# A change to a kernel

A Trainium2 kernel in raw Bass. Each change is traced through the code before it is run; then its result is given, and at the end why.

## The inputs

From the reference program:

~~~python
kernel_name = 'mk_gnn_preln_d2_gnn_r8_e4c010'
~~~

The reference program's inputs, by name, type and shape:

~~~text
x: float32 [2500, 256]
src: int32 [40000]
dst: int32 [40000]
edge_attr_128: float32 [40000, 128]
edge_attr_64: float32 [40000, 64]
L0_gnn_W1: float32 [256, 256]
L0_gnn_att_src1: float32 [4, 64]
L0_gnn_att_dst1: float32 [4, 64]
L0_gnn_b1: float32 [256]
L0_gnn_W2: float32 [256, 256]
L0_gnn_att_src2: float32 [1, 256]
L0_gnn_att_dst2: float32 [1, 256]
L0_gnn_b2: float32 [256]
L1_gnn_W_node: float32 [256, 128]
L1_gnn_b_node: float32 [128]
L1_gnn_W_edge: float32 [128, 128]
L1_gnn_b_edge: float32 [128]
L1_gnn_W_dist: float32 [64, 128]
L1_gnn_b_dist: float32 [128]
L1_gnn_W_comb: float32 [256, 256]
~~~

## The kernel

This version passes the check below. Parts that the changes do not touch are left out, as marked.

~~~python
from contextlib import ExitStack
import concourse.bass as bass
from concourse import mybir
FP32 = mybir.dt.float32
BF16 = mybir.dt.bfloat16
FP8 = mybir.dt.float8e4
U8 = mybir.dt.uint8
I32 = mybir.dt.int32
ALU = mybir.AluOpType
ACT = mybir.ActivationFunctionType
AX_X = mybir.AxisListType.X
P = 128
N, E = 2500, 40000
D = 256
HID = 128
DE, DC = 128, 64
NT = (N + P - 1) // P
NPAD = NT * P
NLAST = N - (NT - 1) * P
TE = 128
ET = (E + TE - 1) // TE
LAST_EDGES = E - (ET - 1) * TE
ER = P
EC = 320
EP = ER * EC
ETP = EP // TE
FULL_ROWS = E // EC
HALF = 64
HALVES = 2 * EC // HALF
KEYS = 4
KEY_ROWS = ETP // KEYS
FULL_KEY_ROWS = (ET - 1) // KEYS
PAD_NODE = NPAD - 1
PAIRS = (ET + 1) // 2
TILES = 2 * PAIRS
# ... lines 36 to 42 stand in the diff
RING = BATCHES * TURN
LANDING = 32
BEHIND = 24
# ... lines 46 to 51 left out
assert all(p * BY_RING[0] >> BY_RING[1] == p // RING and p * BY_MSG[0] >> BY_MSG[1] == p // MSG_RING
# ... lines 53 to 55 left out
GROUP = 4
PAIR = 2
PER_ITER = 2 * GROUP
assert PER_ITER == TURN
FIRST_PART = 160
ATTRS = 2 * 2 * GROUP * 128
NOW_A, NOW_B = 44, 46
NB = 25
NA = N // NB
HOT = NB + NA
# ... lines 66 to 78 left out
def bcast(ap, dims):
    return bass.AP(tensor=ap.tensor, offset=ap.offset, ap=[ap.ap[0], *dims])
# ... lines 81 to 90 left out
class Room:
    def __init__(self, flat):
        self.flat, self.at = flat, 0
        self.size = flat.ap[-1][1]
    def take(self, rows, shape, dt=FP32):
        n = 1
        for d in shape:
            n *= d
        words = -(-n * (1 if dt in (U8, FP8) else 2 if dt == BF16 else 4) // 4)
        assert self.at + words <= self.size, (self.at, words, self.size)
        ap = self.flat[0:rows, self.at:self.at + words]
        self.at += words
        if dt != FP32:
            ap = ap.bitcast(dt)[:, 0:n]
        if len(shape) > 1:
            names = [f"d{i}" for i in range(len(shape))]
            ap = ap.rearrange(f"p ({' '.join(names)}) -> p {' '.join(names)}", **dict(zip(names[1:], shape[1:])))
        return ap
class Kernel:
    def __init__(self, nc, ctx):
        self.nc, self.ctx = nc, ctx
        self.sems = []
    def sb(self, name, shape, dt=FP32, ctx=None):
# ... lines 114 to 116 left out
    def sem(self, name):
        self.sems.append(self.nc.alloc_semaphore(name=name))
        return self.sems[-1]
# ... lines 120 to 128 left out
    k.ident = k.sb("ident", [P, P])
# ... lines 130 to 132 left out
    k.hot = k.sb("hot", [P, EP], U8)
# ... lines 134 to 141 left out
    k.slot = k.sb("slot", [1, STEPS // LIST, LOAD], I32)
# ... lines 143 to 154 left out
    k.w_edge_comb = k.sb("w_edge_comb", [DE, D])
    k.w_comb1 = k.sb("w_comb1", [HID, D])
    k.w_dist = k.sb("w_dist_ext", [DC + 1, HID])
    k.bias3 = k.sb("bias3", [DC + 1, D], BF16)
    k.ones3 = k.sb("ones3", [DC + 1, P], BF16)
    k.ring = k.sb("ring", [P, 2 * RING * ROW])
    k.work = k.sb("work", [P, 3900])
    k.step_ex = k.sb("step_ex", [TE, ETP * 4])
    k.bank = [k.ps(f"bank{i}", [P, 512]) for i in range(8)]
class Rows:
    def __init__(self, k, name, width):
        self.width = width
        self.ring = k.ring[:, 0:2 * RING * width].rearrange("p (s c) -> p s c", c=width)
        self.pairs = k.ring[:, 0:2 * RING * width].rearrange("p (s c) -> p s c", c=2 * width)
        self.landing = [k.sem(f"{name}landing{n}") for n in range(LANDING)]
        self.landed = k.sem(name + "landed")
# ... lines 171 to 181 left out
def prepare_edges(k, block, room, src, dst):
# ... lines 183 to 212 left out
    rows = room.take(P, [NT, TE], I32)
# ... lines 214 to 299 left out
    def _(sp):
# ... lines 301 to 329 left out
        for width, at in ((8, k.spread[4]), (2, k.spread[1])):
            sp.dma_start(at.rearrange("(p j) c -> p (j c)", p=ER).rearrange("p (n j) -> p n j", j=EC),
                         bcast(zeros, [[0, width], [1, EC]])).then_inc(k.zero_out, 16)
        sp.dma_start(k.parts_dram[ET * P:TILES * P, 0:EC], zeros).then_inc(k.zero_out, 16)
        sp.dma_start(k.parts_dram[ET * P:TILES * P, EC:D + HID], zeros[:, 0:D + HID - EC]).then_inc(k.zero_out, 16)
# ... lines 335 to 379 left out
    def early_tables(dve):
# ... lines 381 to 385 left out
        dve.tensor_scalar(k.minus_key[:, :], k.hot_key[:, :], -1.0, None, ALU.mult).then_inc(k.key_ready, 1)
# ... lines 387 to 412 left out
    def _(dve):
# ... lines 414 to 433 left out
        dve.scalar_tensor_tensor(src_f[:, 1, :], src_q, -float(NB), src_i, ALU.mult, ALU.add).then_inc(ab_ready, 1)
# ... lines 435 to 450 left out
    def beside(dve, v):
# ... lines 452 to 465 left out
        elif v == 4:
            link(dve.tensor_reduce(rowflag[:, 1:2], k.stop[:, 1:1 + EC], AX_X, ALU.min))
            dve.tensor_copy(rowflag4, bcast(rowflag, [[1, 2], [0, 4]])).then_inc(flag_ready, 1)
# ... lines 469 to 505 left out
    def find_starts(dve, part):
# ... lines 507 to 512 left out
        elif part == 2:
# ... lines 514 to 517 left out
            dve.scalar_tensor_tensor(k.start_at[:, :], has, float(SKIP), start, ALU.mult, ALU.add).then_inc(k.start_ready, 1)
# ... lines 519 to 522 left out
def at_least(eng, sem, value):
    if not isinstance(value, int) or value > 0:
        eng.wait_ge(sem, value)
def rolled(eng, n, body, by=1):
    body(0)
    if by > 1:
        rounds = (n - 2) // by
        with eng.Fori(0, rounds) as r:
            for i in range(by):
                body(by * r + i + 1)
        for it in range(by * rounds + 1, n):
            body(it)
        return
    with eng.Fori(1, n - 1) as it:
        body(it)
    body(n - 1)
# ... lines 539 to 548 left out
    for it in range(ROLLED, TURNS):
        body(it, it % BATCHES)
def still(v, n):
    return not isinstance(v, int) or v < n
# ... lines 553 to 555 left out
def load_weights(k, block, room, x, w1, att_s1, att_d1, b1, w2, att_s2, att_d2, b2, w_node, b_node, w_edge, b_edge,
                 w_dist, b_dist, w_comb):
    H = att_s1.shape[0]
# ... lines 559 to 568 left out
    preset = k.sem("w_preset")
    w1_in = k.sem("w1_in")
    loaded = k.sem("w_loaded")
    turned = k.sem("w_turned")
    turned_out = k.sem("w_turned_out")
    folded = k.sem("w_folded")
    dve_chain = k.sem("w_chain")
    k.x_in = [k.sem(f"x_in{i}") for i in range(NT // GROUP)]
# ... lines 577 to 581 left out
    def _(act):
        act.wait_ge(preset, 1)
# ... lines 584 to 590 left out
        for n in range(NT // GROUP):
            first, whole = GROUP * n, min(GROUP, NT - 1 - GROUP * n)
            act.dma_start(k.x[:, first:first + whole, :],
                          x[first * P:(first + whole) * P, :].rearrange("(i p) c -> p i c", p=P)
                          ).then_inc(k.x_in[n], 16)
        act.dma_start(k.x[0:NLAST, NT - 1, :], x[(NT - 1) * P:N, :]).then_inc(k.x_in[NT // GROUP - 1], 16)
    def other_weights(act):
# ... lines 598 to 603 left out
        act.dma_start(k.bn[:, :], everywhere(b_node, HID)).then_inc(loaded, 16)
        act.dma_start(k.w_dist[DC:DC + 1, :], b_dist.rearrange("(a n) -> a n", a=1)).then_inc(loaded, 16)
# ... lines 606 to 608 left out
        act.dma_start(k.w_comb1[:, :], w_comb[0:HID, :]).then_inc(loaded, 16)
        act.dma_start(wc2, w_comb[HID:2 * HID, :]).then_inc(loaded, 16)
        act.dma_start(we, w_edge).then_inc(loaded, 16)
        act.dma_start(k.w_dist[0:DC, :], w_dist).then_inc(loaded, 16)
    @block.vector
    def _(dve):
        link = chain(dve, dve_chain)
        links.append(link)
        dve.memset(k.x[:, NT - 1, :], 0.0).then_inc(preset, 1)
# ... lines 618 to 632 left out
    def fold_tensor(pe):
        pe.wait_ge(loaded, 16 * 14)
        pe.transpose(pt, we, k.ident[:, :]).then_inc(turned, 1)
        pe.wait_ge(turned_out, 1)
        pe.matmul(pw, wet, wc2, start=True, stop=True)
        pe.matmul(pb[0:DC + 1, :], bcast(be, [[0, DC + 1]]), wc2, start=True, stop=True).then_inc(folded, 1)
    def fold_vector(dve):
# ... lines 640 to 645 left out
        dve.wait_ge(turned, 1)
        dve.tensor_copy(wet, pt).then_inc(turned_out, 1)
# ... lines 648 to 657 left out
def project_nodes(k, name, block, room, x_in, sums_in, w, heads, table_dram, bias, bias_set=None, x_ready=None,
# ... lines 659 to 661 left out
    table = k.nodes[:, :, 0:cols]
# ... lines 663 to 671 left out
    ps_t = [k.bank[i][:, 0:2 * P].rearrange("p (c n) -> p c n", n=P) for i in range(2)]
# ... lines 673 to 687 left out
    AT_ONCE = 4
    groups = NT // AT_ONCE
    links = []
    def prepare(dve, g):
        for v in range(AT_ONCE * g, AT_ONCE * (g + 1)):
            if x_ready and v % AT_ONCE == 0:
                dve.wait_ge(x_ready[g], 32 if g == groups - 1 else 16)
            if sums_in:
                dve.wait_ge(scaled, v + 1)
            dve.bn_stats(stats[:, v, :], x_in[:, v, :]).then_inc(stat_chain, 1)
# ... lines 698 to 729 left out
    def _(act):
# ... lines 731 to 734 left out
        def body(it):
            for t in range(AT_ONCE):
                v, s = AT_ONCE * it + t, t % 2
                if v + 1 < NT:
                    relu(v + 1, 1 - s)
                act.wait_ge(h_turned, v + 1)
                at_least(act, projected, v - 1)
                act.activation(ht[:, s, :, :], ps_t[s], ACT.Copy).then_inc(ht_ready, 1)
# ... lines 743 to 747 left out
        def body_sums(it):
            for t in range(AT_ONCE):
# ... lines 750 to 753 left out
                act.activation(ht[:, s, 1, :], ps_t[s][:, 1, :], ACT.Relu, bias=k.b1[:, 1:2]).then_inc(ht_ready, 1)
# ... lines 755 to 771 left out
    def _(pe):
        def turn(v, s):
            pe.wait_ge(h_ready, v + 1)
            at_least(pe, ht_ready, v - 1)
            for c in range(2):
                last = pe.transpose(ps_t[s][:, c, :], h[:, s, c * P:(c + 1) * P], k.ident[:, :])
            last.then_inc(h_turned, 1)
# ... lines 779 to 787 left out
        def body(it):
            if middle and it == 2:
                middle(pe)
            for t in range(AT_ONCE):
                v, s = AT_ONCE * it + t, t % 2
                if not isinstance(v, int) or v + 1 < NT:
                    turn(v + 1, 1 - s)
                project(v, s)
# ... lines 796 to 801 left out
    def _(dve):
# ... lines 803 to 808 left out
        def scale(v, s):
# ... lines 810 to 812 left out
            dve.tensor_tensor(h[:, s, :].rearrange("p (h c) -> p h c", h=sums_in), sums,
                              bcast(inv[:, tile, :].rearrange("p a c -> p (a c)"), [[1, sums_in], [0, D // sums_in]]),
                              ALU.mult).then_inc(h_ready, 1)
        if bias_set:
            dve.wait_ge(bias_set, 2)
        if not norm:
            link(dve.reciprocal(inv, x_in.rearrange("p i (h c) -> p i h c", h=sums_in)[:, :, :, D // sums_in]))
            scale(0, 0)
            scale(1, 1)
        def body(it):
            for t in range(AT_ONCE):
                v, s = AT_ONCE * it + t, t % 2
                if not norm and (not isinstance(v, int) or v + 2 < NT):
                    scale(v + 2, s)
                keep(v, s)
                if beside:
                    beside(dve, v)
        if norm:
# ... lines 831 to 833 left out
            for g in range(2, groups):
# ... lines 835 to 837 left out
            for g in range(groups):
                if 0 < g < groups - 1:
                    finish(dve, g + 1)
                body(g)
        else:
            rolled(dve, groups, body)
    return out_ready, alpha_out, stored, 16 * (NT // CH)
def edge_weights(k, name, H, block, room, alpha, table, step_ex, table_dram, rows, gathered, spread_out, attributes,
                 out_ready, alpha_out, stored, all_stored, compare_rest=None, fold=None):
    W = 2 * H
# ... lines 848 to 853 stand in the diff
    ex_rows = k.dram(name + "ex_rows", [ETP, H, TE])
    turns = room.take(P, [2, H * EC])
    sparse = turns.rearrange("p a n -> p (a n)").rearrange("p (j c) -> p j c", c=W)
# ... lines 857 to 859 left out
    parts = room.take(HOT, [3, H, NB], BF16)
# ... lines 861 to 868 left out
    if H == 1:
        start_row_i, start_row = room.take(P, [NT], I32), room.take(P, [NT])
        start_at_row, no_edges = room.take(P, [NT]), room.take(P, [NT])
        row_nodes = room.take(ER, [NT, P])
        ident_b = room.take(P, [P], BF16)
    hot = k.hot[:, :].bitcast(FP8)
    pick = [k.bank[4 + i][:, 0:G * H * NB].rearrange("p (g h b) -> p g h b", g=G, h=H) for i in range(PICKS)]
    F = turns[:, 0, :].rearrange("p (h j) -> p h j", h=H)
    max_rows = turns[:, 1, :].rearrange("p (j h) -> p j h", h=H)
# ... lines 878 to 880 left out
    as_t = free_x[:, (NT - 1) * D - ATTRS:(NT - 1) * D - ATTRS + H * EC].rearrange("p (h j) -> p h j", h=H)
    by_tile = H > 1
    ex_v = (turns.rearrange("p a n -> p (a n)")[0:KEY_ROWS, 0:KEYS * H * TE].rearrange("p (c h q) -> p c h q", c=KEYS, h=H)
            if by_tile else
            free_x[0:VP, H * EC:H * EC + VC * 2 * TE].rearrange("p (c n q) -> p c n q", c=VC, n=2))
    if H == 1:
        at = 1024
        node_rows = free_x[:, at:at + NT * P // 2].bitcast(BF16).rearrange("p (i r) -> p i r", i=NT)
# ... lines 889 to 895 stand in the diff
    ex_ps = ([k.bank[h][:, 0:ETP].rearrange("p (r c) -> p r c", c=KEYS) for h in range(H)] if by_tile else
             [k.bank[0][:, 0:STEPS * 2].rearrange("p (c v n) -> p c v n", c=VC, n=2)])
    def sem(n):
        return k.sem(name + n)
    tab_preset, tab_in, split, rows_read, summed = (sem("tab_preset"), sem("tab_in"), sem("split"), sem("rows_read"),
                                                    sem("summed"))
    first_in, sparse_in = sem("first_in"), sem("sparse_in")
    local_ready, turned, turned_used = sem("local_ready"), sem("turned"), sem("turned_used")
# ... lines 904 to 907 left out
    ex_out, ex_in, ex_turned, dve_chain = sem("ex_out"), sem("ex_in"), sem("ex_turned"), sem("chain")
    if H == 1:
        places_ready, rows_marked, rows_turned = sem("places_ready"), sem("rows_marked"), sem("rows_turned")
        rows_kept, node_picked, node_masked = sem("rows_kept"), sem("node_picked"), sem("node_masked")
    k.ex_used = sem("ex_used")
    def store_halves(eng, n):
        row, at = n // (HALVES // 2), n % (HALVES // 2) * HALF
        tiles = ex_rows.rearrange("(s c) h q -> c s h q", c=HALVES // 2)[n // 2]
        eng.dma_start(tiles[:, :, n % 2 * HALF:(n % 2 + 1) * HALF], ex[row:ER:2, :, at:at + HALF]).then_inc(ex_out, 16)
    @block.sync
    def _(sp):
        sp.wait_ge(alpha_out, 16)
        sp.wait_ge(tab_preset, 1)
        sp.dma_start(tab[NB:HOT, :, :], alpha_dram[0:N, :].rearrange("(a b) h -> a b h", b=NB)).then_inc(tab_in, 16)
        sp.wait_ge(spread_out, 16 * NT)
        sp.dma_start(sparse, spread.rearrange("(p j) c -> p j c", j=EC)).then_inc(sparse_in, 16)
# ... lines 924 to 929 stand in the diff
        if by_tile:
# ... lines 931 to 939 stand in the diff
            pool.iota(places.bitcast(I32), [[1, EC]], base=0, channel_multiplier=0).then_inc(places_ready, 1)
        pool.wait_ge(stored, all_stored)
        if compare_rest:
            pool.wait_ge(k.tile_src_ready, 1)
        for v in range(gathered):
# ... lines 945 to 950 left out
            rows.gather(k, pool, table_dram, v)
        if by_tile:
# ... lines 953 to 958 left out
        if not by_tile:
# ... lines 960 to 966 left out
    def _(act):
        if not by_tile:
            for n in range(NT // 4):
                act.wait_ge(rows_turned, n + 1)
                act.activation(row_nodes[:, 4 * n:4 * n + 4, :], ps_rows[n], ACT.Copy).then_inc(rows_kept, 1)
        act.wait_ge(score_ready, 1)
        act.activation(ex, score, ACT.Exp).then_inc(ex_ready, 1)
# ... lines 974 to 979 stand in the diff
    def _(pe):
        if not by_tile:
            pe.wait_ge(rows_marked, 1)
# ... lines 983 to 988 left out
        for g in range(groups):
# ... lines 990 to 995 left out
            at_least(pe, summed, g + 1 - PICKS)
            for j in range(G):
                columns = hot[0:HOT, (g * G + j) * P:(g * G + j + 1) * P]
                for n in range(3):
                    last = pe.matmul(pick[g % PICKS][:, j, :, :], columns, parts[:, n, :, :], start=n == 0, stop=n == 2)
            last.then_inc(rows_read, 1)
        pe.wait_ge(local_ready, 1)
        pe.matmul(small_r[0:H, 0:ER], local[:, 0, :], k.mirror[:, :], start=True, stop=True).then_inc(turned, 1)
        pe.wait_ge(turned_used, 1)
        pe.matmul(small_r[0:ER, 128:128 + H], across[:, 0, 0:ER], k.ident[0:H, 0:H], start=True,
                  stop=True).then_inc(turned, 1)
        pe.wait_ge(turned_used, 2)
        pe.matmul(small_r[0:ER, 256:256 + H], k.mirror[:, :], carry_r, start=True, stop=True).then_inc(turned, 1)
        pe.wait_ge(local_f_ready, 1)
        pe.matmul(small_f[0:H, 0:ER], local[:, 1, :], k.ident[:, :], start=True, stop=True).then_inc(turned_f, 1)
        pe.wait_ge(turned_f_used, 1)
        pe.matmul(small_f[0:ER, 128:128 + H], across[:, 1, 0:ER], k.ident[0:H, 0:H], start=True,
                  stop=True).then_inc(turned_f, 1)
        if fold:
            fold[0](pe)
# ... lines 1016 to 1024 stand in the diff
            for h in range(H):
# ... lines 1026 to 1036 stand in the diff
        link(dve.tensor_scalar(start_row_i, start_row_i, float(ROW_MUL), None, ALU.mult))
        link(dve.tensor_scalar(start_row_i, start_row_i, ROW_SHIFT, None, ALU.logical_shift_right))
        dve.tensor_scalar(no_edges, k.start_at[:, :], float(SKIP), NEG, ALU.is_ge, ALU.mult)
        dve.scalar_tensor_tensor(start_at_row, start_row_i, -float(EC), k.start_at[:, :], ALU.mult, ALU.add)
        link(dve.tensor_copy(start_row, start_row_i))
        dve.tensor_tensor(node_rows, bcast(k.iota_n[:, :], [[0, NT], [1, P]]), bcast(start_row, [[1, NT], [0, P]]),
                          ALU.is_equal).then_inc(rows_marked, 1)
        dve.wait_ge(places_ready, 1)
        link(dve.tensor_copy(places, places.bitcast(I32)))
# ... lines 1046 to 1052 stand in the diff
                dve.wait_ge(node_masked, i + 1)
                link(dve.tensor_reduce(node_max[:, i - 3:i + 1, 0], picked, AX_X, ALU.add))
        link(dve.tensor_tensor(node_max[:, :, 0], node_max[:, :, 0], no_edges, ALU.add))
    @block.vector
    def _(dve):
# ... lines 1058 to 1063 left out
        link(dve.tensor_scalar(away, k.ident[0:NB, 0:NB], -1.0, -NEG, ALU.add, ALU.mult))
        if compare_rest:
            compare_rest(dve)
        if not by_tile:
# ... lines 1068 to 1070 left out
        for n in range(3):
            once(dve.tensor_copy(parts[:, n, :, :], rest))
            if n < 2:
                once(dve.tensor_tensor(rest, rest, parts[:, n, :, :], ALU.subtract))
        dve.tensor_copy(parts[0:NB, 0, :, :], bcast(away, [[0, H], [1, NB]])).then_inc(split, 1)
        for g in range(groups):
            dve.wait_ge(rows_read, g + 1)
            dve.tensor_reduce(as_t[:, :, g * G:(g + 1) * G].rearrange("p h g -> p g h"), pick[g % PICKS], AX_X,
# ... lines 1079 to 1081 left out
        for c in range(W):
            last = dve.tensor_tensor_scan(full[:, c, :], k.same[:, 0:EC], sparse[:, :, c], first[:, c:c + 1],
                                          ALU.mult, ALU.add)
        link(last)
        dve.wait_ge(summed, groups)
# ... lines 1087 to 1090 left out
        dve.tensor_copy(local[:, 0, :], max_rows[:, 0, :]).then_inc(local_ready, 1)
# ... lines 1092 to 1095 left out
        dve.wait_ge(turned, 1)
# ... lines 1097 to 1099 left out
        dve.wait_ge(turned, 2)
        dve.tensor_copy(carry_r, small_r[0:ER, 128:128 + H]).then_inc(turned_used, 1)
        dve.wait_ge(turned, 3)
        link(dve.tensor_copy(carry[:, 0, :], small_r[0:ER, 256:256 + H]))
        for h in range(H):
            last = dve.scalar_tensor_tensor(max_rows[:, :, h], k.open[:, 1, :], carry[:, 0, h:h + 1],
                                            max_rows[:, :, h], ALU.add, ALU.max)
# ... lines 1107 to 1123 left out
        dve.scalar_tensor_tensor(F, F, SLOPE, F, ALU.mult, ALU.max)
        link(dve.scalar_tensor_tensor(score, score, SLOPE, score, ALU.mult, ALU.max))
        link(dve.tensor_tensor(score, score, F, ALU.subtract))
# ... lines 1127 to 1133 stand in the diff
        link(dve.tensor_tensor(node_max, node_max, alpha[:, :, 0:H], ALU.max))
        dve.tensor_tensor(self_e, alpha[:, :, 0:H], alpha[:, :, H:W], ALU.add)
        link(dve.tensor_tensor(node_max, node_max, alpha[:, :, H:W], ALU.add))
# ... lines 1137 to 1161 stand in the diff
        sp.dma_start(self.sb[0:LAST_EDGES, 0, 1, 0, 0:DC], k.ed[at, :]).then_inc(self.ready[0], 16)
    def load(self, k, sp, n, g):
        at = bass.ds((self.first_tile + GROUP * n) * TE, GROUP * TE)
        sp.dma_start(self.sb[:, g, 0, :, :], k.ea[at, :].rearrange("(t p) c -> p t c", p=TE)
# ... lines 1166 to 1200 stand in the diff
            at_least(sp, turned, GROUP * (n - 1))
            attributes.load(k, sp, n, g)
        def store(n, g):
            sp.wait_ge(parts_ready, PAIR * (n + 1))
# ... lines 1205 to 1214 stand in the diff
                for h in range(2):
# ... lines 1216 to 1222 stand in the diff
            sp.wait_ge(parts_ready, PER_ITER * iters + 1)
            sp.dma_start(k.parts_dram[(ET - 1) * P:ET * P, :], parts[:, 0, 0, :]).then_inc(parts_out[0], 16)
        sp.wait_ge(parts_out[0], 16 * (2 * iters + has_last))
        sp.wait_ge(parts_out[1], 16 * 2 * iters)
        if first_tile > 0:
# ... lines 1228 to 1252 stand in the diff
            if t == 2 * RING - SPARE:
                pool.wait_ge(k.ex_used, 1)
            if t >= 2 * RING and t % 2 == 0:
                pool.wait_ge(summed, t // 2 - RING + NT)
            rows.gather(k, pool, table_dram, t)
        for t in range(TILES - BEHIND, TILES):
# ... lines 1259 to 1288 stand in the diff
                else:
                    need = pe.value_load(k.need[0:1, bass.ds(it, 1), s:s + 1].rearrange("a i s -> a (i s)"), min_val=2,
                                         max_val=TILES)
                    pe.wait_ge(rows.landed, need)
                at_least(pe, added, v + 1 - SUMS)
                pair = rows.pair(slots[s])
                for n in range(2):
# ... lines 1296 to 1312 stand in the diff
            to = acc[:, at, :].rearrange("p a c -> p (a c)")
            dve.tensor_tensor(to, ps[b], to, ALU.add).then_inc(added, 1)
        def body(it, batch):
            before = step_list(dve, regs, k.node_tile_before, it, NT)
            for s in range(TURN):
                v, m = TURN * it + s, s % MSGS
# ... lines 1319 to 1324 stand in the diff
                    if still(v, PAIRS):
                        pair = rows.pair(TURN * batch + s).rearrange("p (x c) -> p x c", c=D // H + 1)
                        weights = step_ex.rearrange("p (v n) h -> p v (n h)", n=2)[:, step, :].rearrange("p a x -> p (a x)")
                        dve.wait_ge(rows.landed, 2 * v + 2)
                        dve.tensor_tensor(pair, pair, bcast(weights, [[1, 2 * H], [0, D // H + 1]]),
                                          ALU.mult).then_inc(msg_ready, 1)
                else:
                    weights = step_ex.rearrange("p (v n) -> p v n", n=2)[:, step, :].rearrange("p a n -> p (a n)")
                    for n in range(2):
                        last = dve.tensor_scalar(onehot[:, m, n, :], k.iota_n[0:TE, :], dst[:, n:n + 1],
                                                 weights[:, n:n + 1], ALU.is_equal, ALU.mult)
                    last.then_inc(onehot_ready, 1)
                if not isinstance(v, int) or v >= SUM_LAG:
                    add(v - SUM_LAG, (s - SUM_LAG) % SUMS, bass.ds(before[s], 1))
                if first_tile > 0 and s == TURN - 1 and (not isinstance(it, int) or 0 < it <= NT):
                    dve.wait_ge(x_in, 16)
                    x_tile = k.x[:, bass.ds(it - 1, 1), :].rearrange("p a c -> p (a c)")
                    dve.tensor_tensor(x_tile, x_tile, k.b2[:, :], ALU.add)
        rolled_ring(dve, body)
        before = step_list(dve, regs[0:SUM_LAG], k.node_tile_before, STEPS // LIST, NT)
        for v in range(STEPS - SUM_LAG, STEPS):
            add(v, v % SUMS, bass.ds(before[v + SUM_LAG - STEPS], 1))
def attention_layer(k, name, H, x_in, sums_in, w, first_tile, tiles, gathered, inputs=None):
    width = D + H
    table = k.nodes[:, :, 0:width]
    alpha = k.nodes[:, :, width:width + 2 * H]
    table_dram = k.dram(name + "table_dram", [NPAD, width])
    spread_out = k.sem(name + "spread_out")
    early = Room(k.work[:, :])
    with k.nc.Block() as block:
        rows = Rows(k, name, width)
# ... lines 1356 to 1363 left out
        if inputs:
            edges_room = Room(k.ring[:, 0:(2 * RING - SPARE) * ROW])
            weights_room = Room(k.ring[:, (2 * RING - SPARE) * ROW:])
# ... lines 1367 to 1377 left out
            x_ready = k.x_in
        out_ready, alpha_out, stored, all_stored = project_nodes(k, name + "p_", block, early, x_in, sums_in, w, H,
                                                                 table_dram, ones_row, ones_set, x_ready, between,
                                                                 middle, beside, behind)
        @block.gpsimd
        def _(pool):
# ... lines 1384 to 1386 left out
            for i in range(NT):
                pool.wait_ge(out_ready, i + 1)
                pool.indirect_dma_start(k.spread[H], bass.IndirectOffsetOnAxis(ap=k.start_at[:, i:i + 1], axis=0),
# ... lines 1390 to 1400 stand in the diff
    with eng.Fori(0, (ROLLED - 1) // by) as r:
        for i in range(by):
            body(by * r + i + 1)
    for it in range(1 + (ROLLED - 1) // by * by, TURNS):
        body(it)
def edge_network(k, table_dram, out):
    acc = k.nodes[:, :, 0:D]
    HELD = TURN
# ... lines 1409 to 1411 left out
    THIRDS = MSG_RING // TURN
# ... lines 1413 to 1416 left out
    room = Room(k.ring[:, :])
    small = Room(k.work[:, :])
    with k.nc.Block() as block:
        def sem(name):
            return k.sem("e_" + name)
        node = room.take(TE, [HELD, 2, HID])
        parts = room.take(P, [HELD, 2, D + HID])
        msg = room.take(TE, [MSG_RING, 2 * D])
        gated = small.take(TE, [GATED, 2, HID])
        gated_t = small.take(HID, [2, 2, TE])
# ... lines 1427 to 1430 left out
        square = parts.rearrange("p s n c -> p (s n c)")[:, 0:NT * D].rearrange("p (i c) -> p i c", c=D)
        ps_t = [k.bank[i][:, 0:2 * TE].rearrange("p (n q) -> p n q", n=2) for i in range(2)]
# ... lines 1433 to 1437 left out
        turned = sem("turned")
        turned_out = sem("turned_out")
# ... lines 1440 to 1464 left out
            def body(it):
                for s in range(TURN):
                    v = TURN * it + s
                    if isinstance(v, int) and v < HELD:
                        continue
                    if still(v, PAIRS):
                        at_least(sp, z_ready, v + 1 - HELD)
                        load_part(sp, v, s)
# ... lines 1473 to 1500 left out
        def _(act):
            def copy_turned(v, s):
                act.wait_ge(turned, v + 1)
                at_least(act, combined, v - 1)
                act.activation(gated_t[:, s % 2, :, :], ps_t[s % 2], ACT.Copy).then_inc(turned_out, 1)
            def tanh(v, s, slot):
                act.wait_ge(z_ready, v + 1)
                at_least(act, summed, v - MSG_RING + NT)
                act.activation(msg[:, slot, :], z[:, s % 2, :], ACT.Tanh).then_inc(msg_ready, 1)
            def body(it, third):
                for s in range(TURN):
                    v = TURN * it + s
                    if still(v + 1, PAIRS):
                        copy_turned(v + 1, s + 1)
                    if (not isinstance(v, int) or v > 0) and still(v - 1, PAIRS):
                        tanh(v - 1, s + 1, (TURN * third + s - 1) % MSG_RING)
# ... lines 1517 to 1523 left out
            for g in range(FEWS):
                few = slice(FEW * g, FEW * (g + 1))
                act.wait_ge(added, final_after(g) + 1)
                act.activation(square[:, few, :], acc[:, few, :], ACT.Square).then_inc(square_ready, 1)
# ... lines 1528 to 1530 left out
        def _(pe):
            def turn(v, s):
                pe.wait_ge(gated_ready, v + 1)
                at_least(pe, turned_out, v - 1)
                for n in range(2):
                    last = pe.transpose(ps_t[s % 2][:, n, :], gated[:, s % GATED, n, :], k.ident[0:TE, 0:TE])
                last.then_inc(turned, 1)
            def combine(v, s):
                pe.wait_ge(turned_out, v + 1)
# ... lines 1540 to 1544 left out
            def scatter(v, s, slot):
                b = s % SUMS
                pe.wait_ge(msg_ready, v + 1 if still(v, PAIRS) else PAIRS)
# ... lines 1548 to 1558 left out
            def body(it):
                slots = step_list(pe, regs, k.msg_slot, it, MSG_RING)
                for s in range(TURN):
                    v = TURN * it + s
                    if still(v + 1, PAIRS):
                        turn(v + 1, s + 1)
                    if still(v, PAIRS):
                        combine(v, s)
                    if not isinstance(v, int) or v >= PLACE_LAG:
                        scatter(v - PLACE_LAG, (s - PLACE_LAG) % TURN, slots[s])
# ... lines 1569 to 1574 left out
        def _(dve):
            link = chain(dve, dve_chain)
            regs = [dve.alloc_register(f"e_tile{s}") for s in range(LIST)]
            def gate(v, s, it):
# ... lines 1579 to 1582 left out
                dve.tensor_tensor(gated[:, s % GATED, :, :], node[:, r, :, :], parts[0:TE, r, :, D:D + HID],
                                  ALU.mult).then_inc(gated_ready, 1)
# ... lines 1585 to 1590 left out
            def place(v, s):
                at_least(dve, summed, v + 1 - MSGS)
                dst = step_dst[:, bass.ds(v, 1), :].rearrange("p a n -> p (a n)")
                dve.tensor_tensor(onehot[:, s % MSGS, :, :], bcast(k.iota_n[0:TE, :], [[0, 2], [1, P]]),
                                  bcast(dst, [[1, 2], [0, P]]), ALU.is_equal).then_inc(onehot_ready, 1)
# ... lines 1596 to 1600 left out
            def body(it):
                before = step_list(dve, regs, k.node_tile_before, it, NT)
                for s in range(TURN):
                    v = TURN * it + s
                    if still(v + 2, PAIRS):
                        gate(v + 2, s + 2, it + (s + 2) // TURN)
                    if still(v, PAIRS):
                        add_part(v, s)
                    if still(v, PAIRS):
                        place(v, s)
                    if not isinstance(v, int) or v >= SUM_LAG:
                        add(v - SUM_LAG, (s - SUM_LAG) % TURN, bass.ds(before[s], 1))
                    for g in range(FEWS):
                        if isinstance(v, int) and v == final_after(g) + 4:
                            reduce(g)
                        if isinstance(v, int) and v == final_after(g) + 7:
                            finish(g)
# ... lines 1618 to 1655 left out
        k.ea, k.ed, k.x_dram = edge_attr_128, edge_attr_64, x
# ... lines 1657 to 1678 left out
~~~

## The check

Each version is built for the chip and then run in the instruction-level simulator with its race detector on. The run must end, and the outputs must be finite and agree with the reference within bounds. A version can fail by a data race, a semaphore race, a deadlock, NaN or inf, wrong values, a read of memory that it has not written, or a refusal by the build. The simulator fills memory that was never written with NaN and refuses most reads of bytes that still belong to an earlier tile. The race detector takes semaphore waits and drains, with what follows from them, as order. Queue order serves between TensorE's matmuls and transposes, except in the row-tile case below; on another engine it does not order a compute instruction's write after an earlier compute instruction's read, whatever the distance. It also counts as data races, when nothing orders them, two engines on one PSUM bank and 32-partition quadrant, reads included; two matmuls from different row tiles of one tiling mode into one bank and quadrant; and two Pool instructions in which different Q7 cores both read or both write the same 16 partitions, the cores being counted from each operand's start partition. A wait on an engine's compute instruction covers its earlier compute instructions. Most reads of SBUF or PSUM bytes last written under another tensor's name are refused, padding included.

## Change 1, to the kernel above

~~~diff
--- before.py
+++ after.py
@@ -36,7 +36,8 @@
 STEPS = PAIRS + NT - 1
 TURN = 8
 TURNS = STEPS // TURN
-ROLLED = 19
+ROLLED = 17
+AHEAD_A, AHEAD_B = 2, 1
 VC = 2
 VP = STEPS // VC
 BATCHES = 5
@@ -848,6 +849,7 @@
     G = 500 // (H * NB)
     groups = EC // G
     PICKS = 4
+    NODE_PICKS = 2
     alpha_dram = k.alpha_dram[H]
     spread = k.spread[H]
     max_rows_dram = k.dram(name + "max_rows", [EP, H])
@@ -889,7 +891,7 @@
         places = free_x[:, at + NT * P // 2:at + NT * P // 2 + EC]
         picked = free_x[:, (NT - 1) * D - 4 * EC:].rearrange("p (i j) -> p i j", j=EC)
         ps_rows = [k.bank[i][:, 0:4 * P].rearrange("p (i n) -> p i n", i=4) for i in range(5)]
-        ps_node = [k.bank[4 + i][:, 0:EC] for i in range(PICKS)]
+        ps_node = [k.bank[2 + i][:, 0:EC] for i in range(NODE_PICKS)]
     own, own_d = full[:, 0:H, :], full[:, H:W, :]
     score = ex = own
     small_r, small_f = k.bank[0], k.bank[1]
@@ -924,6 +926,12 @@
         if by_tile:
             sp.wait_ge(max_ready, 1)
             sp.dma_start(max_rows_dram.rearrange("(p j) h -> p j h", j=EC), max_rows).then_inc(max_out, 16)
+        def load_ahead():
+            sp.wait_ge(rows_read, groups)
+            for g in range(2):
+                attributes.load(k, sp, g, g)
+        if not by_tile:
+            load_ahead()
         sp.wait_ge(ex_ready, 1)
         for n in range(HALVES // 2):
             store_halves(sp, n)
@@ -931,9 +939,7 @@
             sp.wait_ge(max_out, 16)
             sp.wait_ge(ex_out, 16 * HALVES)
             sp.dma_start(ex_v, ex_rows.rearrange("(p c) h q -> p c h q", c=KEYS)).then_inc(ex_in, 16)
-        sp.wait_ge(rows_read, groups)
-        for g in range(2):
-            attributes.load(k, sp, g, g)
+            load_ahead()
     @block.gpsimd
     def _(pool):
         if not by_tile:
@@ -974,6 +980,7 @@
         act.wait_ge(ex_ready, 1)
         for n in range(HALVES // 2, HALVES):
             store_halves(act, n)
+        attributes.copy_ahead(act)
         act.wait_ge(self_ready, 1)
         act.activation(self_x, self_e, ACT.Exp).then_inc(self_done, 1)
     @block.tensor
@@ -1016,9 +1023,11 @@
         if not by_tile:
             pe.wait_ge(max_ready, 1)
             for i in range(NT):
-                at_least(pe, node_masked, i + 1 - PICKS)
-                pe.matmul(ps_node[i % PICKS], row_nodes[:, i, :], max_rows[:, :, 0], start=True, stop=True
+                at_least(pe, node_masked, i + 1 - NODE_PICKS)
+                pe.matmul(ps_node[i % NODE_PICKS], row_nodes[:, i, :], max_rows[:, :, 0], start=True, stop=True
                           ).then_inc(node_picked, 1)
+                if i % 2 and NT - i < 2 * TURN * attributes.ahead:
+                    attributes.work_ahead(k, pe, TURN * attributes.ahead - (NT - i) // 2 - 1)
         pe.wait_ge(turned_f_used, 2)
         pe.wait_ge(ex_in, 16 if by_tile else 16 * VC)
         if by_tile:
@@ -1026,11 +1035,21 @@
                 for c in range(KEYS):
                     last = pe.transpose(ex_ps[h][:, :, c], ex_v[:, c, h, :], k.ident[0:KEY_ROWS, 0:KEY_ROWS])
                 last.then_inc(ex_turned, 1)
+            for u in range(TURN * attributes.ahead):
+                attributes.work_ahead(k, pe, u)
         else:
             for c in range(VC):
                 for n in range(2):
                     last = pe.transpose(ex_ps[0][:, c, :, n], ex_v[:, c, n, :], k.ident[0:VP, 0:VP])
             last.then_inc(ex_turned, 1)
+    def keep_weights(dve):
+        for h in range(H):
+            dve.wait_ge(ex_turned, h + 1)
+            if by_tile:
+                last = dve.tensor_copy(step_ex[:, :, h], ex_ps[h].rearrange("p r c -> p (r c)"))
+            else:
+                last = dve.tensor_copy(step_ex, ex_ps[h].rearrange("p c v n -> p (c v n)"))
+        last.then_inc(k.ex_used, 1)
     def mark_rows(dve, link):
         link(dve.tensor_scalar(start_row_i, k.start_at[:, :], 6, None, ALU.logical_shift_right))
         dve.tensor_copy(ident_b, k.ident[:, :])
@@ -1046,7 +1065,7 @@
     def pick_nodes(dve, link):
         for i in range(NT):
             dve.wait_ge(node_picked, i + 1)
-            last = dve.scalar_tensor_tensor(picked[:, i % 4, :], places, start_at_row[:, i:i + 1], ps_node[i % PICKS],
+            last = dve.scalar_tensor_tensor(picked[:, i % 4, :], places, start_at_row[:, i:i + 1], ps_node[i % NODE_PICKS],
                                             ALU.is_equal, ALU.mult)
             last.then_inc(node_masked, 1)
             if i % 4 == 3:
@@ -1127,7 +1146,9 @@
         dve.sem_inc(score_ready, 1)
         if fold:
             fold[1](dve)
+        attributes.set_ones(dve)
         if by_tile:
+            keep_weights(dve)
             dve.wait_ge(max_in, 16 * NT)
         else:
             pick_nodes(dve, link)
@@ -1137,25 +1158,35 @@
         dve.scalar_tensor_tensor(node_max, node_max, SLOPE, node_max, ALU.mult, ALU.max)
         link(dve.scalar_tensor_tensor(self_e, self_e, SLOPE, self_e, ALU.mult, ALU.max))
         dve.tensor_tensor(self_e, self_e, node_max, ALU.subtract).then_inc(self_ready, 1)
+        if not by_tile:
+            keep_weights(dve)
         dve.wait_ge(self_done, 1)
         dve.wait_ge(stored, all_stored)
-        for h in range(H):
-            loop = table[:, :, h * (D // H + 1):(h + 1) * (D // H + 1)]
-            dve.tensor_tensor(loop, loop, bcast(self_x[:, :, h], [[H, NT], [0, D // H + 1]]), ALU.mult)
-        for h in range(H):
-            dve.wait_ge(ex_turned, h + 1)
-            if by_tile:
-                last = dve.tensor_copy(step_ex[:, :, h], ex_ps[h].rearrange("p r c -> p (r c)"))
-            else:
-                last = dve.tensor_copy(step_ex, ex_ps[h].rearrange("p c v n -> p (c v n)"))
-        last.then_inc(k.ex_used, 1)
+    def self_loop(dve, i):
+        loop = table[:, i, :].rearrange("p (h c) -> p h c", h=H)
+        dve.tensor_tensor(loop, loop, bcast(self_x[:, i, :], [[1, H], [0, D // H + 1]]), ALU.mult)
+    return self_loop
 class Attributes:
-    def __init__(self, k, name, first_tile):
-        self.first_tile = first_tile
-        room = (k.x[0:TE, 0:NT - 1, :].rearrange("p i c -> p (i c)")[:, (NT - 1) * D - ATTRS:] if first_tile == 0
-                else k.hot[0:TE, 0:4 * ATTRS].bitcast(FP32))
+    def __init__(self, k, name, first_tile, ahead):
+        self.first_tile, self.ahead = first_tile, ahead
+        bytes_of_x = (NT - 1) * D - ATTRS
+        if first_tile == 0:
+            room = k.x[0:TE, 0:NT - 1, :].rearrange("p i c -> p (i c)")[:, bytes_of_x:]
+            products = Room(k.work[:, :])
+        else:
+            room = k.hot[0:TE, 0:4 * ATTRS].bitcast(FP32)
+            products = Room(k.hot[:, 4 * ATTRS:8 * ATTRS].bitcast(FP32))
         self.sb = room.rearrange("p (g n t c) -> p g n t c", g=2, n=2, t=GROUP)
+        self.turned_sb = products.take(DE, [2, 2, P])
+        self.parts = products.take(P, [2, PAIR, D + HID])
+        self.used = products.at
+        self.ps_t = [k.bank[4 + i][:, 0:2 * P].rearrange("p (n c) -> p n c", c=P) for i in range(2)]
+        self.ps_p = [k.bank[6 + i][:, 0:D + HID] for i in range(2)]
         self.ready = [k.sem(f"{name}attrs_in{g}") for g in range(2)]
+        self.preset_zero, self.preset = k.sem(name + "preset_zero"), k.sem(name + "preset")
+        self.turned, self.turned_out = k.sem(name + "turned"), k.sem(name + "turned_out")
+        self.parts_made, self.parts_ready = k.sem(name + "parts_made"), k.sem(name + "parts_ready")
+        self.parts_out = [k.sem(f"{name}parts_out{g}") for g in range(2)]
     def load_last(self, k, sp):
         at = bass.ds((ET - 1) * TE, LAST_EDGES)
         sp.dma_start(self.sb[0:LAST_EDGES, 0, 0, 0, :], k.ea[at, :]).then_inc(self.ready[0], 16)
@@ -1166,35 +1197,77 @@
                      ).then_inc(self.ready[g], 16)
         sp.dma_start(self.sb[:, g, 1, :, 0:DC], k.ed[at, :].rearrange("(t p) c -> p t c", p=TE)
                      ).then_inc(self.ready[g], 16)
-def sum_messages(k, name, H, block, room, table_dram, acc, step_ex, rows, gathered, attributes, first_tile, tiles):
+    def set_ones(self, dve):
+        for n in range(2):
+            dve.memset(self.sb[:, n, 1, :, DC:], 0.0).then_inc(self.preset_zero, 1)
+        dve.wait_ge(self.preset_zero, 2)
+        dve.memset(self.sb[:, 0, 1, :, DC:DC + 1], 1.0).then_inc(self.preset, 1)
+        dve.memset(self.sb[:, 1, 1, :, DC:DC + 1], 1.0).then_inc(self.preset, 1)
+    def turn(self, k, pe, u, j, it):
+        if isinstance(u, int) and u == 0:
+            pe.wait_ge(self.preset, 2)
+        pe.wait_ge(self.ready[j // GROUP], 32 * it + 32)
+        at_least(pe, self.turned_out, u - 1)
+        for n in range(2):
+            last = pe.transpose(self.ps_t[j % 2][:, n, 0:TE], self.sb[:, j // GROUP, n, j % GROUP, :],
+                                k.ident[0:TE, 0:TE])
+        last.then_inc(self.turned, 1)
+    def products(self, k, pe, u, j):
+        pe.wait_ge(self.turned_out, u + 1)
+        at_least(pe, self.parts_ready, u - 1)
+        ea_t, ed_t = self.turned_sb[:, j % 2, 0, :], self.turned_sb[0:DC + 1, j % 2, 1, :]
+        pe.matmul(self.ps_p[j % 2][:, 0:D], k.ones3[:, :], k.bias3[:, :], start=True, stop=False)
+        pe.matmul(self.ps_p[j % 2][:, 0:D], ea_t, k.w_edge_comb[:, :], start=False, stop=True)
+        pe.matmul(self.ps_p[j % 2][:, D:D + HID], ed_t, k.w_dist[:, :], start=True, stop=True
+                  ).then_inc(self.parts_made, 1)
+    def work_ahead(self, k, pe, u):
+        if u == 0:
+            self.turn(k, pe, 0, 0, 0)
+        if u + 1 < TURN * self.ahead:
+            self.turn(k, pe, u + 1, (u + 1) % TURN, (u + 1) // TURN)
+        self.products(k, pe, u, u % TURN)
+    def copy_turned(self, act, u, j):
+        act.wait_ge(self.turned, u + 1)
+        at_least(act, self.parts_made, u - 1)
+        act.activation(self.turned_sb[:, j % 2, :, 0:TE], self.ps_t[j % 2][:, :, 0:TE], ACT.Copy).then_inc(self.turned_out, 1)
+    def copy_parts(self, act, u, j, it):
+        act.wait_ge(self.parts_made, u + 1)
+        slot = j // PAIR % 2
+        if j % PAIR == 0:
+            at_least(act, self.parts_out[slot], 16 * (2 * it + j // GROUP))
+        act.activation(self.parts[:, slot, j % PAIR, :], self.ps_p[j % 2], ACT.Copy).then_inc(self.parts_ready, 1)
+    def copy_turn(self, act, it):
+        for j in range(PER_ITER):
+            self.copy_turned(act, PER_ITER * it + j, j)
+            self.copy_parts(act, PER_ITER * it + j, j, it)
+    def copy_ahead(self, act):
+        n = TURN * self.ahead
+        self.copy_turned(act, 0, 0)
+        for u in range(n):
+            if u + 1 < n:
+                self.copy_turned(act, u + 1, (u + 1) % TURN)
+            self.copy_parts(act, u, u % TURN, u // TURN)
+def sum_messages(k, name, H, block, room, table_dram, acc, step_ex, rows, gathered, attributes, first_tile, tiles,
+                 self_loop):
     cols = D + H
     SUMS = 4
     iters = tiles // PER_ITER
     has_last = tiles % PER_ITER
-    assert has_last in (0, 1) and ROLLED <= iters and iters + has_last < TURNS
+    ahead = attributes.ahead
+    assert has_last in (0, 1) and ROLLED + ahead <= iters and iters + has_last < TURNS
     def sem(n):
         return k.sem(name + n)
     MSGS = 4
     onehot = room.take(TE, [MSGS, 2, P])
     step_dst = k.step_dst[:, :].rearrange("p (v n) -> p v n", n=2)
     ps = [k.bank[i][:, 0:cols] for i in range(SUMS)]
-    attrs = attributes.sb
-    attrs_t = room.take(DE, [2, 2, P])
-    parts = room.take(P, [2, PAIR, D + HID])
-    ps_t = [k.bank[4 + i][:, 0:2 * P].rearrange("p (n c) -> p n c", c=P) for i in range(2)]
-    ps_p = [k.bank[6 + i][:, 0:D + HID] for i in range(2)]
+    parts, parts_ready, parts_out, turned = (attributes.parts, attributes.parts_ready, attributes.parts_out,
+                                             attributes.turned)
     onehot_ready = sem("onehot_ready")
     msg_ready = sem("msg_ready")
     summed = sem("summed_step")
     added = sem("added")
-    preset = sem("preset")
-    preset_zero = sem("preset_zero")
     x_in = sem("x_in")
-    turned = sem("turned")
-    turned_out = sem("turned_out")
-    parts_made = sem("parts_made")
-    parts_ready = sem("parts_ready")
-    parts_out = [sem(f"parts_out{g}") for g in range(2)]
     @block.sync
     def _(sp):
         def load(n, g):
@@ -1205,10 +1278,6 @@
             at = bass.ds((first_tile + PAIR * n) * P, PAIR * P)
             sp.dma_start(k.parts_dram[at, :].rearrange("(t p) c -> p t c", p=P),
                          parts[:, g, :, :]).then_inc(parts_out[g], 16)
-        if first_tile > 0:
-            sp.wait_ge(k.ex_used, 1)
-            sp.dma_start(k.x[:, 0:NT - 1, :], k.x_dram[0:(NT - 1) * P, :].rearrange("(i p) c -> p i c", p=P)
-                         ).then_inc(x_in, 16)
         def body(it):
             for g in range(2):
                 n = 2 * it + g
@@ -1216,7 +1285,14 @@
                     store(2 * n + h, h)
                 if not isinstance(n, int) or n + 2 < 2 * iters:
                     load(n + 2, g)
-        rolled(sp, iters, body)
+        body(0)
+        if first_tile > 0:
+            sp.wait_ge(k.ex_used, 1)
+            sp.dma_start(k.x[:, 0:NT - 1, :], k.x_dram[0:(NT - 1) * P, :].rearrange("(i p) c -> p i c", p=P)
+                         ).then_inc(x_in, 16)
+        with sp.Fori(1, iters - 1) as it:
+            body(it)
+        body(iters - 1)
         if has_last:
             sp.wait_ge(turned, GROUP * (2 * iters - 1))
             attributes.load_last(k, sp)
@@ -1228,25 +1304,12 @@
             sp.wait_ge(x_in, 16)
     @block.scalar
     def _(act):
-        act.wait_ge(k.ex_used, 1)
-        def copy_turned(u, j):
-            act.wait_ge(turned, u + 1)
-            at_least(act, parts_made, u - 1)
-            act.activation(attrs_t[:, j % 2, :, 0:TE], ps_t[j % 2][:, :, 0:TE], ACT.Copy).then_inc(turned_out, 1)
-        def copy_parts(u, j, it):
-            act.wait_ge(parts_made, u + 1)
-            slot = j // PAIR % 2
-            if j % PAIR == 0:
-                at_least(act, parts_out[slot], 16 * (2 * it + j // GROUP))
-            act.activation(parts[:, slot, j % PAIR, :], ps_p[j % 2], ACT.Copy).then_inc(parts_ready, 1)
-        def body(it):
-            for j in range(PER_ITER):
-                copy_turned(PER_ITER * it + j, j)
-                copy_parts(PER_ITER * it + j, j, it)
-        rolled(act, iters, body)
+        with act.Fori(ahead, iters - 1) as it:
+            attributes.copy_turn(act, it)
+        attributes.copy_turn(act, iters - 1)
         if has_last:
-            copy_turned(PER_ITER * iters, 0)
-            copy_parts(PER_ITER * iters, 0, iters)
+            attributes.copy_turned(act, PER_ITER * iters, 0)
+            attributes.copy_parts(act, PER_ITER * iters, 0, iters)
     @block.gpsimd
     def _(pool):
         for t in range(gathered, TILES):
@@ -1259,30 +1322,15 @@
             rows.report(pool, t)
     @block.tensor
     def _(pe):
-        pe.wait_ge(preset, 2)
         pe.wait_ge(k.ex_used, 1)
-        def turn(u, j, it):
-            pe.wait_ge(attributes.ready[j // GROUP], 32 * it + 32)
-            at_least(pe, turned_out, u - 1)
-            for n in range(2):
-                last = pe.transpose(ps_t[j % 2][:, n, 0:TE], attrs[:, j // GROUP, n, j % GROUP, :],
-                                    k.ident[0:TE, 0:TE])
-            last.then_inc(turned, 1)
-        def products(u, j):
-            pe.wait_ge(turned_out, u + 1)
-            at_least(pe, parts_ready, u - 1)
-            ea_t, ed_t = attrs_t[:, j % 2, 0, :], attrs_t[0:DC + 1, j % 2, 1, :]
-            pe.matmul(ps_p[j % 2][:, 0:D], k.ones3[:, :], k.bias3[:, :], start=True, stop=False)
-            pe.matmul(ps_p[j % 2][:, 0:D], ea_t, k.w_edge_comb[:, :], start=False, stop=True)
-            pe.matmul(ps_p[j % 2][:, D:D + HID], ed_t, k.w_dist[:, :], start=True, stop=True
-                      ).then_inc(parts_made, 1)
         slot_regs = [pe.alloc_register(f"{name}slot{s}") for s in range(LIST)]
         def body(it, batch):
             slots = step_list(pe, slot_regs, k.slot, it, RING)
             for s in range(TURN):
                 v, b = TURN * it + s, s % SUMS
-                if still(v, tiles):
-                    turn(v, s, it)
+                u = v + TURN * ahead
+                if still(u, tiles):
+                    attributes.turn(k, pe, u, s, it + ahead)
                 pe.wait_ge(onehot_ready, v + 1)
                 if H > 1:
                     pe.wait_ge(msg_ready, v + 1 if still(v, PAIRS) else PAIRS)
@@ -1296,17 +1344,12 @@
                     last = pe.matmul(ps[b], onehot[:, s % MSGS, n, :], pair[:, n * cols:(n + 1) * cols],
                                      start=n == 0, stop=n == 1)
                 last.then_inc(summed, 1)
-                if still(v, tiles):
-                    products(v, s)
+                if still(u, tiles):
+                    attributes.products(k, pe, u, s)
         rolled_ring(pe, body)
     @block.vector
     def _(dve):
         regs = [dve.alloc_register(f"{name}tile{s}") for s in range(LIST)]
-        for n in range(2):
-            dve.memset(attrs[:, n, 1, :, DC:], 0.0).then_inc(preset_zero, 1)
-        dve.wait_ge(preset_zero, 2)
-        dve.memset(attrs[:, 0, 1, :, DC:DC + 1], 1.0).then_inc(preset, 1)
-        dve.memset(attrs[:, 1, 1, :, DC:DC + 1], 1.0).then_inc(preset, 1)
         def add(v, b, at):
             dve.wait_ge(summed, v + 1)
             at_least(dve, added, v)
@@ -1319,6 +1362,9 @@
                 step = bass.ds(v, 1)
                 dst = step_dst[:, step, :].rearrange("p a n -> p (a n)")
                 at_least(dve, summed, v + 1 - MSGS)
+                if isinstance(v, int) and v < TURN:
+                    for i in range(s * NT // TURN, (s + 1) * NT // TURN):
+                        self_loop(dve, i)
                 if H > 1:
                     dve.tensor_tensor(onehot[:, m, :, :], bcast(k.iota_n[0:TE, :], [[0, 2], [1, P]]),
                                       bcast(dst, [[1, 2], [0, P]]), ALU.is_equal).then_inc(onehot_ready, 1)
@@ -1390,11 +1436,12 @@
                                         alpha[:, i, :], None, bounds_check=EP - 1,
                                         oob_is_err=False).then_inc(spread_out, 16)
         step_ex = k.step_ex[:, :].rearrange("p (t h) -> p t h", h=H) if H > 1 else k.step_ex[:, 0:STEPS * 2]
-        attributes = Attributes(k, name, first_tile)
-        edge_weights(k, name + "w_", H, block, Room(k.work[:, :]), alpha, table, step_ex, table_dram, rows, gathered,
+        attributes = Attributes(k, name + "t_", first_tile, AHEAD_A if first_tile == 0 else AHEAD_B)
+        self_loop = edge_weights(k, name + "w_", H, block, Room(k.work[:, :]), alpha, table, step_ex, table_dram, rows, gathered,
                      spread_out, attributes, out_ready, alpha_out, stored, all_stored, compare_rest, fold)
-        sum_messages(k, name + "s_", H, block, Room(k.work[:, :]), table_dram, table, step_ex, rows, gathered,
-                     attributes, first_tile, tiles)
+        onehots = Room(k.work[:, 2048:])
+        sum_messages(k, name + "s_", H, block, onehots, table_dram, table, step_ex, rows, gathered, attributes,
+                     first_tile, tiles, self_loop)
     k.free_sems()
 def rolled_turns(eng, body, by=1):
     body(0)
~~~

### Trace

1. The diff by hunk.
- ROLLED goes from 19 to 17, and AHEAD_A, AHEAD_B = 2, 1 are added.
- `ps_node` moves from banks 4-7 to banks 2, 3.
- SP's `load_ahead` comes earlier when H == 1.
- ACT gets `copy_ahead`.
- PE gets `work_ahead`: inside the node loop for H == 1, after the ex transposes for H = 4.
- `keep_weights` and `set_ones` move on DVE.
- `self_loop` moves into the first summing turn.
- `Attributes` owns `turned_sb`, `parts`, banks 4-7 and their semaphores. Its products lie in `k.work[0:2048]` (layer A) or in `k.hot` bytes 8192-16384 (layer B).
- SP's x load moves after `body(0)`. ACT's `ex_used` wait is gone. The PE attribute work is shifted by `ahead` turns. The onehots move to `k.work[:, 2048:]`.

2. Counts. NT=20, ET=313, PAIRS=157, STEPS=176, TURNS=22. FIRST_PART=160 gives A: iters 20, has_last 0. The other 153 tiles give B: iters 19, has_last 1. The assertion: A 17+2=19 <= 20, B 17+1=18 <= 19, and 20 < 22 both times. It holds.

3. Do symbolic turns overrun the tiles? The largest rolled turn is at most 16. A: u reaches 18*8+7=151 < 160. B: 17*8+7=143 < 152. Unrolled A ends with turn 17, u=152..159, waiting `ready` for 32*19+32=640. Twenty loads per g give 640. B at turn 18 has only u=152, waiting 640 on ready[0]: 19 loads give 608 and `load_last` adds 32. `load_last` waits for turned 148, reached in turn 17's work. No overrun and no missing count.

4. Does ROLLED=17 skip turns? `rolled_turns` handles any remainder: the tail begins at `1 + (ROLLED - 1) // by * by`. The head of `rolled_ring` and ACT's loop over `third` are left out, so they cannot be counted here. The printed tail `range(ROLLED, TURNS)` is consistent with a head sized by ROLLED % 5, as 19 already needed.

5. B's node loop. `if i % 2 and NT - i < 16` fires at i=5,7,...,19. u = 8-(20-i)//2-1 gives 0 at i=5, 1 at i=7, and 7 at i=19. All eight are produced once. Turn u+1 stops at 7. In A, u runs 0..15, matching `copy_ahead` with n=16.

6. Can the ahead work deadlock? ACT for u=4 waits parts_out[0] >= 16, so SP must store. In B SP passes `load_ahead` (rows_read), `ex_ready` and `store_halves`, then enters `body(0)`. It waits parts_ready 2, 4, then turned 4, parts_ready 6, 8, then turned 8. All come from the eight ahead tiles. The `ex_used` wait follows `body(0)`, so it does not block them. In A, u=8 needs ready[0] >= 64: load(2,0) needs turned 4 only. u=8 also needs parts_out[0] >= 32, from stores 0 and 2. Later SP iterations continue the same way. ACT takes `self_ready` afterwards, and no ahead step depends on `self_done`. No cycle is found.

7. Is `preset` reached? `set_ones` stands on DVE before `pick_nodes` and before `keep_weights`, and PE's first `turn` waits for 2. It stands after `fold[1](dve)`, so the wait also covers the folded weights and fold reads of PSUM. Its memsets touch columns DC onward of `self.sb[:, :, 1]` and the loads there columns 0:DC, so they are disjoint.

8. A's `turned_sb` and `parts` overlay `turns` (2560 words), including `ex_v`. ACT writes only after `turned` >= 1, whose transposes follow the last read of `ex_v` on PE. The Trainium skill's PSUM page states that matmuls start and complete in program order. F and `max_rows` were finished through score, ex_out, max_out and ex_in, on which PE waited. Closed.

9. B's products lie in `k.hot`. PE's picks there precede its attribute transposes, and DVE waited rows_read before `set_ones`. SP loads after rows_read = groups. The size is 2*2*128 + 2*2*384 = 2048 words, exactly 8192 bytes. Closed.

10. Banks. In B, `ps_node` uses 2, 3, `small_f` bank 1, `ex_ps` bank 0 and the ahead work 4-7. Reuse waits `node_masked` i-1. ACT's reads of `ps_rows` must finish before PE uses `row_nodes`; that wait's line is left out, but the operand needed it already. Bank 4 in the ahead work follows DVE's reads of `pick`: `max_ready` or ex_in orders these. Summing on banks 0-3 still waits `ex_used`, which in B follows all node masks and the ex copy. Different banks do not collide, by the Trainium skill's PSUM page.

11. B's x load overwrites `free_x` after `ex_used`. `ex_used` follows `pick_nodes` on DVE, and ex_turned follows ex_in after the ex stores. Picked, places and ex are dead by then. Closed.

12. `self_loop`: slices s*20//8 cover 0-2, 2-5, ..., 17-20. Step v adds to a tile of at most v, whose product is issued at or before step v. `add(v)` waits summed v+1, PE waited onehot_ready v+1, and DVE issued that after the product. So the read of `acc` is ordered. `stored` is awaited earlier, so the table DMA has read its bytes.

13. Does a onehot overwrite `self_x` before step 7 reads it? Onehots cover work words 2048-3072. In A `turns` ends at 2560, and the place of `self_x` after it is left out. `parts` takes 150 words, with tab, rest and across also there, so `self_x` may lie past 3072. In B, `row_nodes` (2560 words) fills much of this range and is dead. No printed line shows an overlap.

14. ACT no longer waits `ex_used`. Its writes go only to the product buffers closed in steps 8 and 9, and DVE's remaining pre-summing work reads other tensors. Reuse is guarded by parts_made, parts_ready and parts_out.

15. Forecast: no printed line gives a failure. The riskiest new access is ACT's write of `turned_sb` over `ex_v`, closed by `act.wait_ge(self.turned, u + 1)`. What remains open is the unseen placement of `self_x` and the unseen loop heads that depend on ROLLED. A pass is expected.

Verdict before the run: it passes the check (chance of passing: 75 in 100).

### Result

The version failed with a data race.

~~~text
RaceCondition: Single-core race (core 0)
READ(step_ex) without proper synchronization with prior op WRITE(step_ex) which is DVE instruction #966, but this READ is only synchronized with DVE instructions through #965.
Prior Instruction I-10326 : DVE TensorCopy wait:S[bw_ex_turned]>=1 out=[dt.float32@step_ex_set:[[1280, 128], [1, 352]]] in=[dt.float32@bank0_set:[[512, 128], [1, 352]]]  update:S[bw_ex_used]++1
Current Instruction I-14805 : DVE TensorScalarPtr out=[dt.float32@work_set+2048:[[3900, 128], [1, 128]]] in=[dt.float32@iota_n_set:[[128, 128], [1, 128]], dt.float32@step_dst_set:[[352, 128], [1, 1]], dt.float32@step_ex_set:[[1280, 128], [1, 1]]] op0=AluOpType.is_equal reverse0=False op1=AluOpType.mult reverse1=False apply_transpose=False is_tensor_scalar_addr=False is_scalar_tensor_tensor=False is_tensor_tensor_scan=False negate_second_output=False 
~~~

## Trying a fix

The message pairs DVE instruction #966, the `tensor_copy` of bank 0 into `step_ex` that increments `bw_ex_used`, with the layer B `tensor_scalar` at `work_set+2048` that takes `weights[:, n:n + 1]` from `step_ex`; that read is ordered only through #965. Before the change, the `preset_zero` memsets followed the copy, and `dve.wait_ge(preset_zero, 2)` covered it. `set_ones` now carries that wait to a point before `keep_weights`. In layer B the copy also follows the increment of `self_ready`, so `self_done` covers nothing later than #965. In layer A a later `link` covers the copies. A repair must make DVE wait for its own last copy. `k.ex_used` already marks it, so a wait inside `keep_weights` serves both layers and stands before every reader.

~~~diff
--- before.py
+++ after.py
@@ -1051,4 +1051,5 @@
                 last = dve.tensor_copy(step_ex, ex_ps[h].rearrange("p c v n -> p (c v n)"))
         last.then_inc(k.ex_used, 1)
+        dve.wait_ge(k.ex_used, 1)
     def mark_rows(dve, link):
         link(dve.tensor_scalar(start_row_i, k.start_at[:, :], 6, None, ALU.logical_shift_right))
~~~

The wait covers the copy and every earlier DVE instruction, so the `step_ex` reads and the first onehot writes are ordered. The count is 1 once per layer, and the increment depends only on `ex_turned` and earlier DVE work, so the wait adds no cycle. No space is added. The remaining risk is a second race hidden in layer B's summing, such as the onehots over `k.work[:, 2048:]` or the moved x load; a pass is likelier. Chance of passing: 80 in 100.

The patched version passed the check.

The pass confirms that waiting on `k.ex_used` orders the `step_ex` reads; the patched version was not run on a chip. It cures the fault. In layer A the wait is more than needed, since later waits already cover the copies; there DVE now waits for them before `dve.wait_ge(max_in, 16 * NT)`. The change is otherwise kept, and no other printed place needs mending.

## Why change 1 failed

The rule comes from the check and its message: on one engine other than TensorE, a write and a later read of the same bytes need a wait that reaches the write, or a drain. At the head of summing, `dve.wait_ge(preset_zero, 2)` gave it.

On a chip harm is unlikely. The Trainium skill's VectorE page measures stale scalar operands in consecutive ops and says one intervening DVE op removes that. Here `self_loop` issues two, for tiles 0 and 1. That is a measurement, not a guarantee.

The trace in hindsight. Step 7 treated the moved `dve.wait_ge(self.preset_zero, 2)` only as a way for PE to reach `preset`. It did not ask what the wait had protected on DVE in its old place. Step 14 then closed with "DVE's remaining pre-summing work reads other tensors", and step 12 followed only the table bytes through `self_loop`. No step visited the DVE read of `step_ex` in the H == 1 branch.

The printed lines were enough, so step 15's "no printed line gives a failure" is false. Nor did another printed wait reach the copy (the body of `step_list` is left out, and the message confirms that nothing in it does): at v=0 `at_least(dve, summed, v + 1 - MSGS)` gives -3 and issues nothing, and `stored` does not depend on the copy.

Steps 2, 3 and 5 recount correctly. Step 6's "load(2,0) needs turned 4 only" is too narrow: in `body(0)` SP reaches that load after two stores that wait for parts_ready 2 and 4. Those come from the ahead tiles, so its finding of no cycle is not upset.

To carry over. When a block holding a wait moves ahead of a write on the same engine, other than TensorE, list every later read or write of those bytes that the wait had ordered after that write. Check that for each of them a drain remains, or a semaphore chain that starts at the write itself or at a later compute instruction of that engine and is waited on before the access, in every layer variant.
